# A change to a kernel

A Trainium2 kernel in raw Bass. Each change is traced through the code before it is run; then its result is given, and at the end why.

## The inputs

From the reference program:

~~~python
kernel_name = 'mk_gnn_preln_d4_gnn_r16_358d30'
~~~

The reference program's inputs, by name, type and shape:

~~~text
x: float32 [3125, 64]
src: int32 [100000]
dst: int32 [100000]
edge_attr_64: float32 [100000, 64]
L0_gnn_Ws: float32 [4, 64, 256]
L0_gnn_attn_l: float32 [4, 4, 64]
L0_gnn_attn_r: float32 [4, 4, 64]
L0_gnn_gat_bias: float32 [4, 256]
L0_gnn_h_bias: float32 [64]
L1_gnn_msg_W1: float32 [192, 128]
L1_gnn_msg_b1: float32 [128]
L1_gnn_msg_W2: float32 [128, 64]
L1_gnn_msg_b2: float32 [64]
L1_gnn_node_W1: float32 [128, 128]
L1_gnn_node_b1: float32 [128]
L1_gnn_node_W2: float32 [128, 64]
L1_gnn_node_b2: float32 [64]
L1_gnn_ln_scale: float32 [64]
L1_gnn_ln_offset: float32 [64]
L2_gnn_Wl: float32 [3, 64, 64]
L2_gnn_Wr: float32 [3, 64, 64]
L2_gnn_b: float32 [3, 64]
L2_gnn_gamma: float32 [3, 64]
L2_gnn_beta: float32 [3, 64]
L2_gnn_Wp: float32 [64, 192]
L2_gnn_bp: float32 [64]
L3_gnn_W: float32 [64, 64]
L3_gnn_b: float32 [64]
~~~

## The kernel

This version passes the check below. Parts that the changes do not touch are left out, as marked.

~~~python
from contextlib import ExitStack
import numpy as np
import concourse.bass as bass
from concourse import mybir
from concourse.alu_op_type import AluOpType as ALU
f32 = mybir.dt.float32
bf16 = mybir.dt.bfloat16
f16 = mybir.dt.float16
i32 = mybir.dt.int32
ACT = mybir.ActivationFunctionType
AX = mybir.AxisListType
N, E, D = 3125, 100000, 64
P = 125
T = N // P
GT = 5
NG = T // GT
ROWLEN = P
NROW = E // ROWLEN
HALF = NROW // 2
BLK = 4
NBLK = E // BLK
CH = 8
BPC = CH // BLK
HEADS = 4
L0, L2 = 4, 3
HID = 128
KEYCAP = 4095
KEYMUL = 4096
FAR = -1.0e30
MAXG = E // CH + (E // P) // CH + 3 * T + 2
AW = HEADS * (D + 1)
ROW0 = D + 1 + HEADS + 1
WIN = 784
WT, WP = 7, 112
BANK = 512
EXACT = 2048
RING = 5
PASSES = L2 + 1
def build(nc, x_in, src_in, dst_in, attr_in, W0, al0, ar0, gb0, hb0, mW1, mb1, mW2, mb2, nW1, nb1,
          nW2, nb2, lnS, lnO, Wl2, Wr2, b2_, gam2, bet2, Wp2, bp2, W3, b3, out):
    ctx = ExitStack()
    with ctx:
        def sb(name, shape, dt=f32):
            return ctx.enter_context(nc.sbuf_tensor(name, shape, dt))
        def pb(name, shape):
            return ctx.enter_context(nc.psum_tensor(name, shape, f32))
        def sem(name):
            return ctx.enter_context(nc.semaphore(name))
        def dram(name, shape, dt=f32):
            return nc.dram_tensor(name, shape, dt, kind="Internal").ap()
        starts_d = dram("starts_d", [N + 1], i32)
        keys_d = dram("keys_d", [N])
        meta_d = dram("meta_d", [N, 4], i32)
        rec_d = dram("rec_d", [MAXG, P, CH + BPC], i32)
        tab0_d = dram("tab0_d", [N + 1, ROW0])
        tab1_d = dram("tab1_d", [N + 1, HID + 1])
        tab2_d = dram("tab2_d", [N + 1, D])
        hist_d = dram("hist_d", [64 * 64, 1])
        cnt_d = dram("cnt_d", [L0 * WIN, N], f16)
        invd_d = dram("invd_d", [N])
        ident = sb("ident", [128, 128])
        ones = sb("ones", [1, 128])
        tail_end = sb("tail_end", [1, 1], i32)
        nodeid = sb("nodeid", [P, T])
        nodeid_i = sb("nodeid_i", [P, T], i32)
# ... lines 66 to 76 left out
        def share(part, parts, shape, dt=f32):
            words = int(np.prod(shape)) if dt in (f32, i32) else (int(np.prod(shape)) + 1) // 2
            lo = at[part]
            at[part] = lo + words
            assert at[part] <= 23620, (part, at[part])
            v = arena[0:parts, lo:lo + words]
            v = v if dt == f32 else v.bitcast(dt)[:, 0:int(np.prod(shape))]
            names = ["a", "b", "c"][:len(shape)]
            if len(shape) > 1:
                v = v.rearrange(f"p ({' '.join(names)}) -> p {' '.join(names)}", **dict(zip(names, shape)))
            return v
# ... lines 88 to 127 left out
        idx = sb("idx", [P, 2, CH + BPC], i32)
        rows = sb("rows", [P, 2, CH, HID + 1])
        zz = sb("zz", [P, CH + 1, HEADS])
        pz = sb("pz", [P, CH + 1, HEADS])
        pe = sb("pe", [P, CH + 1, HEADS])
        mnew = sb("mnew", [P, HEADS])
        acc = sb("acc", [P, HEADS, D + 1])
        prod = share("first", P, [CH, HEADS, D + 1])
        rsave = sb("rsave", [P, HEADS])
        ids8 = sb("ids8", [P, CH])
        wofs = sb("wofs", [P, 1])
        iota_w_i = share("first", P, [WIN], i32)
        iota_w = share("first", P, [WIN], f16)
# ... lines 141 to 164 left out
        OHC = NROW // T
# ... lines 166 to 202 left out
        WL = sb("WL", [D, L0 + 1, 2 * HEADS])
# ... lines 204 to 208 left out
        def bank(b, parts=128, n=1):
            return ps[0:parts, b * BANK:(b + n) * BANK]
        firsts_ps = bank(0, P, 2).rearrange("p (b c) -> p b c", b=2)[:, :, 0:HALF]
        acc_ps = bank(0, P)[:, 0:AW].rearrange("p (h d) -> p h d", h=HEADS)
        ctT_ps = bank(1, WP).bitcast(f16)[:, 0:WT * 128].rearrange("p (k c) -> p k c", k=WT)
        cnt_ps = bank(2, P, 2).rearrange("p (b c) -> p b c", b=2)[:, :, 0:WIN // 2]
# ... lines 215 to 269 left out
        s_rows = sem("rows_ready")
        s_free = sem("rows_free")
        s_z = sem("scores_ready")
        s_p = sem("probs_ready")
        s_u = sem("tile_sums_ready")
        s_uTp = sem("sums_transposed")
# ... lines 276 to 289 left out
        s_mm = sem("group_product_made")
        s_mms = sem("group_product_copied")
        s_mm2 = sem("group_second_product_made")
        s_mm2s = sem("group_second_product_used")
        s_bn = sem("features_centered")
        s_bns = sem("feature_deviation_made")
        s_scale = sem("feature_scale_made")
        s_hTall = sem("features_normed")
        s_stage = sem("layer_weights_staged")
        s_tab1 = sem("message_table_made")
        s_tab2 = sem("sum_tables_made")
        s_land1 = [sem(f"message_rows_landed{i}") for i in range(2)]
        s_at = sem("edge_features_staged")
        s_atTp = sem("edge_features_transposed")
        s_atT = sem("edge_transpose_copied")
        s_pre = sem("node_parts_staged")
        s_hidp = sem("hidden_made")
        s_hid = sem("hidden_rectified")
        s_msg = sem("messages_made")
        s_msgu = sem("messages_used")
        s_oh = sem("one_hots_made")
        s_hist = sem("counts_made")
        s_histo = sem("counts_summed")
        s_histst = sem("counts_stored")
        s_deg = sem("counts_gathered")
        s_srcc = sem("senders_loaded")
        s_out = sem("output_ready")
        s_own = sem("tile_begun")
        s_ones = sem("one_hots_of_chunk_made")
        s_prod = sem("weighted_rows_made")
        s_accp = sem("weighted_rows_summed")
        s_cnt = sem("window_counted")
        s_cntu = sem("one_hots_used")
        s_cb = sem("counts_copied")
        s_ctTp = sem("window_counts_transposed")
        s_ctT = sem("window_transpose_copied")
        s_cntst = sem("window_counts_stored")
        s_dense = sem("count_bound_made")
        s_invd = sem("inverse_degrees_made")
        s_invst = sem("inverse_degrees_stored")
        s_invb = sem("inverse_degrees_spread")
        s_parts = sem("feature_parts_made")
        s_ring = [sem(f"counts_landed{i}") for i in range(RING)]
        s_ringf = sem("counts_tile_used")
        s_aggp = sem("sums_in_psum")
        s_aggT = sem("sums_copied")
        s_fstart = sem("features_ready_to_transpose")
        s_trall = sem("features_transposed_all")
        s_hTc = sem("features_transpose_kept")
        s_y = sem("layer_product_made")
        s_yc = sem("layer_product_kept")
        s_back = sem("features_back_by_node")
        s_backc = sem("new_table_rows_copied")
        s_xd = sem("layer_added_to_x")
        s_aggtr = sem("gathered_sums_transposed")
        s_outst = sem("output_stored")
        MAXC = MAXG - 1
        def wait_reg(eng, sem_, value):
            eng.wait_ge(sem_, value).then_inc(s_gate, 1)
        def is_dense(eng):
            return eng.value_load(dense_i[0:1, 0:1], min_val=0, max_val=1)
        def chunk_range(eng, t):
            lo = eng.value_load(cs_i[0:1, bass.ds(t, 1)], min_val=0, max_val=MAXC)
            hi = eng.value_load(cs_i[0:1, bass.ds(t + 1, 1)], min_val=1, max_val=MAXC)
            return lo, hi
        def chunk_count(eng):
            return eng.value_load(cs_i[0:1, T:T + 1], min_val=2, max_val=MAXC)
        block = ctx.enter_context(nc.Block())
        @block.sync
        def _(eng):
            with nc.allow_non_contiguous_dma("the receivers of every 125th edge, and node records"):
                eng.dma_start(firsts_i[:, :], dst_in.rearrange("(k m) -> m k", m=ROWLEN)[0:1, :])\
                   .then_inc(s_first, 16)
                for l in range(L0):
                    eng.dma_start(W0k[:, l, :, :], W0[l].rearrange("k (h d) -> k h d", h=HEADS)).then_inc(s_w0, 16)
                    for hh in range(2):
                        eng.dma_start(W0s[hh * D:(hh + 1) * D, l, :, :],
                                      W0[l].rearrange("k (a b d) -> k b a d", a=2, b=2)[:, hh]).then_inc(s_w0, 16)
                eng.dma_start(alr[:, 0, :, :, :], al0.unsqueeze(0).to_broadcast([D, L0, HEADS, D])).then_inc(s_w0, 16)
                eng.dma_start(alr[:, 1, :, :, :], ar0.unsqueeze(0).to_broadcast([D, L0, HEADS, D])).then_inc(s_w0, 16)
# ... lines 370 to 406 left out
                eng.dma_start(tab0_d[N:N + 1, 0:D + 1], padrow[:, 0:D + 1]).then_inc(s_pad, 16)
                eng.dma_start(tab0_d[N:N + 1, D + 1:ROW0],
                              padrow[:, HID + 1:HID + 2 + HEADS]).then_inc(s_pad, 16)
                eng.dma_start(tab1_d[N:N + 1, :], padrow[:, 0:HID + 1]).then_inc(s_pad, 16)
# ... lines 411 to 420 left out
                def load_index(c, b):
                    eng.dma_start(idx[:, b, :], rec_d[bass.ds(c, 1)].rearrange("o p c -> (o p) c"))\
                       .then_inc(s_idx[b], 16)
                def relay_pass(k, landed, per_chunk):
                    with eng.Fori(0, pairs) as n:
                        following = eng.snap((n + 1) % pairs)
                        for b in range(2):
                            eng.wait_ge(landed[b], (k * pairs + n + 1) * 16 * per_chunk).then_inc(s_rows, 1)
                            load_index(following * 2 + b, b)
# ... lines 430 to 450 left out
        def _(eng):
# ... lines 452 to 500 left out
            def scatter_table(table, width, k):
                for t in range(T):
                    eng.indirect_dma_start(out=table, out_offset=bass.IndirectOffsetOnAxis(ap=perm[:, t:t + 1], axis=0),
                                           in_=tab[:, t, 0:width], in_offset=None).then_inc(s_tabst, 16)
                wait_reg(eng, s_tabst, (k + 1) * 16 * T)
            attr_blocks = attr_in.rearrange("(k m) d -> k (m d)", m=BLK)
            def gather_pass(k, table, width, landed, edges=False):
                with eng.Fori(0, pairs) as n:
                    for b in range(2):
                        eng.wait_ge(s_idx[b], (k * pairs + n + 1) * 16)
                        wait_reg(eng, s_free, (k * pairs + n) * 2 + b + 1)
                        for s in range(CH):
                            eng.indirect_dma_start(out=rows[:, b, s, 0:width], out_offset=None, in_=table,
                                                   in_offset=bass.IndirectOffsetOnAxis(ap=idx[:, b, s:s + 1], axis=0))\
                               .then_inc(landed[b], 16)
# ... lines 516 to 521 left out
            with eng.Fori(0, L0) as layer:
                wait_reg(eng, s_tabr, (layer + 1) * T)
                scatter_table(tab0_d, ROW0, layer)
                gather_pass(layer, tab0_d, ROW0, s_land)
            eng.wait_ge(s_tab1, 2)
            scatter_table(tab1_d, HID + 1, L0)
# ... lines 528 to 537 left out
                    for t in range(T):
                        b = t % RING
                        wait_reg(eng, s_ringf, layer * T + (t + 1))
                        eng.indirect_dma_start(out=cring[:, b, :], out_offset=None, in_=cnt_d,
                                               in_offset=bass.IndirectOffsetOnAxis(ap=perm[:, t:t + 1], axis=0))\
                           .then_inc(s_ring[b], 16)
            with eng.If(dense == 0):
                with eng.Fori(0, PASSES) as layer:
                    wait_reg(eng, s_tab2, layer + 1)
                    scatter_table(tab2_d, D, layer + (L0 + 1))
                    gather_pass(layer + (L0 + 1), tab2_d, D, s_land)
            eng.wait_ge(s_out, 1)
            for t in range(T):
                eng.indirect_dma_start(out=out, out_offset=bass.IndirectOffsetOnAxis(ap=perm[:, t:t + 1], axis=0),
                                       in_=x[:, t, :], in_offset=None).then_inc(s_outst, 16)
            eng.wait_ge(s_outst, 16 * T)
        @block.scalar
        def _(eng):
            def deviations(k):
                eng.wait_ge(s_var, k)
                eng.activation(std[:, :], stat[:, :], ACT.Sqrt).then_inc(s_std, 1)
            deviations(1)
            for g in range(NG):
                j = slice(g * GT, (g + 1) * GT)
                eng.wait_ge(s_itr, g + 1)
                eng.activation(tr5[0:D, :, :], tr_ps[0:D, :, 0:P], ACT.Copy).then_inc(s_itrs, 1)
                eng.wait_ge(s_imm, g + 1)
                eng.activation(tab[:, j, D + 1:D + 1 + HEADS], mm_ps[:, :, 0:HEADS], ACT.Copy)
                eng.activation(er[:, j, :], mm_ps[:, :, HEADS:2 * HEADS], ACT.Copy)
                eng.drain().then_inc(s_tabr, GT)
            def tile_rest(layer, t):
                done = layer * T + t + 1
                eng.wait_ge(s_hn, done)
                eng.activation(hs[:, :], hn_ps, ACT.Copy).then_inc(s_hs, 1)
                eng.activation(tab[:, bass.ds(t, 1), 0:D].rearrange("p o d -> p (o d)"), hn_ps, ACT.Copy)
                eng.wait_ge(s_hTp, done)
                eng.activation(hT[:, :], hT_ps, ACT.Copy).then_inc(s_hT, 1)
                eng.wait_ge(s_elr, done)
                eng.activation(tab[:, bass.ds(t, 1), D + 1:D + 1 + HEADS].rearrange("p o d -> p (o d)"),
                               elr_ps[:, 0:HEADS], ACT.Copy)
                eng.activation(er[:, bass.ds(t, 1), :].rearrange("p o d -> p (o d)"),
                               elr_ps[:, HEADS:2 * HEADS], ACT.Copy)
                eng.drain().then_inc(s_tabr, 1)
                eng.wait_ge(s_cntst, done * 16)
                eng.wait_ge(s_ctTp, done)
                eng.activation(ctT, ctT_ps[:, :, 0:P], ACT.Copy).then_inc(s_ctT, 1)
                eng.wait_ge(s_ctT, done)
                eng.dma_start(cnt_d[bass.ds(layer * WIN, WIN), bass.ds(t * P, P)].rearrange("(k p) i -> p k i", p=WP),
                              ctT).then_inc(s_cntst, 16)
            eng.wait_ge(s_cs, 1)
            chunks = chunk_count(eng)
            with eng.Fori(0, L0) as layer:
                with eng.Fori(0, T) as t:
                    lo, hi = chunk_range(eng, t)
                    done = layer * T + t + 1
                    eng.wait_ge(s_z, layer * chunks + lo + 1)
                    eng.activation(pe[:, :, :], pz[:, :, :], ACT.Exp).then_inc(s_p, 1)
                    with eng.If(t > 0):
                        tile_rest(layer, eng.snap((t + (T - 1)) % T))
                    with eng.Fori(lo + 1, hi) as c:
                        eng.wait_ge(s_z, layer * chunks + c + 1)
                        eng.activation(pe[:, :, :], pz[:, :, :], ACT.Exp).then_inc(s_p, 1)
                    eng.wait_ge(s_cnt, done)
                    eng.activation(cb.rearrange("p (b c) -> p b c", b=2), cnt_ps, ACT.Copy).then_inc(s_cb, 1)
                    eng.wait_ge(s_uTp, done)
                    eng.activation(uT[:, :, :], uT_ps, ACT.Copy).then_inc(s_uT, 1)
                tile_rest(layer, T - 1)
            eng.wait_ge(s_wTp, 1)
            eng.activation(wT[:, :, :], wT_ps, ACT.Copy).then_inc(s_wT, 1)
            deviations(2)
            for g in range(NG):
                j = slice(g * GT, (g + 1) * GT)
                eng.wait_ge(s_tr, g + 1)
                eng.activation(tr5[0:D, :, :], tr_ps[0:D, :, 0:P], ACT.Copy).then_inc(s_trs, 1)
                eng.wait_ge(s_mm, g + 1)
                eng.activation(tab[:, j, 0:HID], mm_ps, ACT.Copy).then_inc(s_mms, 1)
            eng.drain().then_inc(s_tab1, 1)
            with eng.Fori(0, T) as t:
                lo, hi = chunk_range(eng, t)
                with eng.Fori(lo, hi) as c:
                    eng.wait_ge(s_rows, chunks * L0 + c + 1)
                    eng.activation(at_s[:, :, :], attr[:, bass.ds(c % 2, 1), :, :].rearrange("p o s d -> p (o s) d"),
                                   ACT.Copy).then_inc(s_at, 1)
                    eng.wait_ge(s_atTp, c + 1)
                    eng.activation(atT[:, :, :], atT_ps, ACT.Copy).then_inc(s_atT, 1)
                    for q in range(2):
                        eng.wait_ge(s_hidp, c * 2 + q + 1)
                        eng.activation(hidT[:, q, :, :], hid_ps[q], ACT.Relu).then_inc(s_hid, 1)
            eng.wait_ge(s_w1, 16 * 13)
            for g in range(NG):
                eng.wait_ge(s_tr, NG + g + 1)
                eng.activation(tr5[:, :, :], tr_ps[:, :, 0:P], ACT.Copy).then_inc(s_trs, 1)
                eng.wait_ge(s_mm, NG + g + 1)
                eng.activation(zT5[:, :, :], mmT_ps[:, :, 0:P], ACT.Relu, bias=nb1c[:, 0:1]).then_inc(s_mms, 1)
            deviations(3)
            deviations(4)
            eng.wait_ge(s_trall, 1)
            eng.activation(hTall, tiles_ps[0:D, :, 0:P], ACT.Copy).then_inc(s_hTc, 1)
            dense = is_dense(eng)
            def gathered_sums(k):
                with eng.If(dense == 0):
                    eng.wait_ge(s_aggtr, k)
                    eng.activation(aggT[0:D, :].rearrange("p (t n) -> p t n", n=P), tiles_ps[0:D, :, 0:P], ACT.Copy)\
                       .then_inc(s_aggT, 1)
            with eng.Fori(0, L2) as layer:
# ... lines 643 to 648 left out
                eng.wait_ge(s_scale, layer + 1)
                eng.activation(hTall, yT, ACT.Relu, bias=bnst[:, 6:7], scale=bnst[:, 5:6]).then_inc(s_hTall, 1)
                eng.wait_ge(s_back, layer + 1)
                eng.activation(tab[:, :, 0:D], tiles_ps[0:P, :, 0:D], ACT.Copy).then_inc(s_backc, 1)
            deviations(5)
            eng.wait_ge(s_trall, 2)
            eng.activation(hTall, tiles_ps[0:D, :, 0:P], ACT.Copy).then_inc(s_hTc, 1)
            deviations(6)
            gathered_sums(PASSES)
        @block.tensor
        def _(eng):
            eng.wait_ge(s_firstf, 1)
            eng.wait_ge(s_const, 1)
            for b in range(2):
                last = eng.matmul(firsts_ps[:, b, :], ones[0:1, 0:P], firsts[0:1, b * HALF:(b + 1) * HALF],
                                  start=True, stop=True)
            last.then_inc(s_firstp, 1)
            eng.wait_ge(s_WL, 1)
            eng.wait_ge(s_h, 1)
            for g in range(NG):
                if g:
                    eng.wait_ge(s_tabr, g * GT)
                for j in range(GT):
                    last = eng.transpose(tr_ps[0:D, j, 0:P], h[:, g * GT + j, :], ident[0:P, 0:P])
                last.then_inc(s_itr, 1)
                eng.wait_ge(s_itrs, g + 1)
                for j in range(GT):
                    last = eng.matmul(mm_ps[:, j, 0:2 * HEADS], tr5[0:D, j, :], WL[:, 0, :], start=True, stop=True)
                last.then_inc(s_imm, 1)
            eng.wait_ge(s_cs, 1)
            chunks = chunk_count(eng)
            eng.wait_ge(s_tabr, T)
            def sum_chunk(c):
                wait_reg(eng, s_prod, c + 1)
                for k in range(CH):
                    last = eng.matmul(acc_ps, ident[0:P, 0:P], prod[:, k, :, :], start=(k == 0), stop=(k == CH - 1))
                last.then_inc(s_accp, 1)
                wait_reg(eng, s_ones, c + 1)
                for k in range(CH):
                    for b in range(2):
                        last = eng.matmul(cnt_ps[:, b, :], ident16[0:P, 0:P],
                                          onehot[:, k, b * (WIN // 2):(b + 1) * (WIN // 2)],
                                          start=False, stop=False, skip_group_check=True)
                last.then_inc(s_cntu, 1)
            def tile_rest(layer, t):
                done = layer * T + t + 1
                wait_reg(eng, s_uT, done)
                wl = W0s[:, bass.ds(layer, 1), :, :].rearrange("p o k d -> p (o k) d")
                eng.matmul(hn_ps, uT[:, 0, :], wl[:, 0, :], start=True, stop=False)
                eng.matmul(hn_ps, uT[:, 1, :], wl[:, 1, :], start=False, stop=False)
                eng.matmul(hn_ps, ident[0:P, 0:P], gbs[:, bass.ds(layer, 1), :].rearrange("p o d -> p (o d)"),
                           start=False, stop=True).then_inc(s_hn, 1)
                wait_reg(eng, s_hs, done)
                eng.transpose(hT_ps, hs[:, :], ident[0:P, 0:P]).then_inc(s_hTp, 1)
                wait_reg(eng, s_hT, done)
                eng.matmul(elr_ps, hT[:, :], WL[:, bass.ds(layer + 1, 1), :].rearrange("p o d -> p (o d)"),
                           start=True, stop=True).then_inc(s_elr, 1)
                wait_reg(eng, s_cb, done + 1)
                for k in range(WT):
                    last = eng.transpose(ctT_ps[:, k, 0:P], cb[:, k * WP:(k + 1) * WP], ident16[0:P, 0:P])
                last.then_inc(s_ctTp, 1)
            with eng.Fori(0, L0) as layer:
                with eng.Fori(0, T) as t:
                    done = layer * T + t + 1
                    lo, hi = chunk_range(eng, t)
                    wait_reg(eng, s_own, done)
                    own = tab[:, bass.ds(t, 1), 0:D + 1].to_broadcast([P, HEADS, D + 1])
                    eng.matmul(acc_ps, ident[0:P, 0:P], own, start=True, stop=True).then_inc(s_accp, 1)
                    wait_reg(eng, s_cb, done)
                    for b in range(2):
                        eng.matmul(cnt_ps[:, b, :], ident16[0:P, 0:P], zeros16[:, 0:WIN // 2], start=True, stop=False,
                                   skip_group_check=True)
                    with eng.If(t > 0):
                        tile_rest(layer, eng.snap((t + (T - 1)) % T))
                    with eng.Fori(lo, hi) as c:
                        sum_chunk(layer * chunks + c)
                    for b in range(2):
                        last = eng.matmul(cnt_ps[:, b, :], ident16[0:P, 0:P], zeros16[:, 0:WIN // 2], start=False, stop=True,
# ... lines 727 to 759 left out
            with eng.Fori(0, T) as t:
                lo, hi = chunk_range(eng, t)
                wait_reg(eng, s_oh, t + 1)
                for k in range(OHC):
                    last = eng.matmul(hist_ps, oh[:, 0, k, :], oh[:, 1, k, :], start=(k == 0), stop=(k == OHC - 1))
                last.then_inc(s_hist, 1)
                with eng.Fori(lo, hi) as c:
                    wait_reg(eng, s_at, c + 1)
                    for k in range(CH // 2):
# ... lines 769 to 801 left out
            def transpose_features(k):
                eng.wait_ge(s_h, 2 + k)
                for t in range(T):
                    last = eng.transpose(tiles_ps[0:D, t, 0:P], h[:, t, :], ident[0:P, 0:P])
                last.then_inc(s_trall, 1)
                eng.wait_ge(s_hTc, k)
# ... lines 808 to 859 left out
        def _(eng):
            V = nc.vector
# ... lines 862 to 878 left out
            for t in range(T):
                V.tensor_scalar(wide[:, 0:ROWLEN], drows[:, t, :], nodeid[:, t:t + 1], 0.0, ALU.is_lt, ALU.add,
                                accum_out=pf[0][:, t:t + 1])
                V.drain()
            V.scalar_tensor_tensor(pf[1][:, :], krow[:, :], float(ROWLEN), pf[0][:, :], ALU.mult, ALU.add)
            V.drain()
            V.tensor_copy(start_i[:, :], pf[1][:, :]).then_inc(s_start, 2)
# ... lines 886 to 891 left out
            V.drain()
            V.scalar_tensor_tensor(pf[4][:, :], pf[2][:, :], float(-BLK), pf[3][:, :], ALU.mult, ALU.add)
            V.drain()
            V.tensor_scalar(pi[1][:, :], pf[4][:, :], float(BLK - 1), None, ALU.add)
            V.drain()
            V.tensor_scalar(pi[2][:, :], pi[1][:, :], 2, None, ALU.logical_shift_right)
            V.drain()
            V.tensor_scalar(pf[0][:, :], pi[2][:, :], float(KEYCAP), float(KEYMUL), ALU.min, ALU.mult)
            V.tensor_scalar(pi[1][:, :], pi[2][:, :], 1.0, None, ALU.add)
            V.drain()
# ... lines 902 to 916 left out
            V.tensor_copy(perm[:, :], meta[:, :, 0]).then_inc(s_perm, 1)
            V.tensor_copy(tab[:, :, ROW0 - 1], meta[:, :, 0])
            V.tensor_scalar(pi[0][:, :], meta[:, :, 1], 2, None, ALU.logical_shift_right)
            V.tensor_copy(pf[1][:, :], meta[:, :, 1])
# ... lines 921 to 927 left out
            V.drain().then_inc(s_nch, 1)
            V.scalar_tensor_tensor(edge_cur[:, :, 1], edge_cur[:, :, 0], float(-BLK), pf[1][:, :], ALU.mult, ALU.add)
            V.scalar_tensor_tensor(edge_cur[:, :, 2], edge_cur[:, :, 0], float(-BLK), pf[2][:, :], ALU.mult, ALU.add)
            V.memset(cs_a[:, 0:1], 0.0)
            V.memset(cs_b[:, 0:1], 0.0)
# ... lines 933 to 951 left out
            V.drain().then_inc(s_cs, 1)
            chunks = chunk_count(eng)
            V.sem_inc(s_recfree, 2)
            with eng.Fori(0, T) as t:
                lo, hi = chunk_range(eng, t)
                V.tensor_copy(cur[:, :], edge_cur[:, bass.ds(t, 1), :].rearrange("p o c -> p (o c)"))
                with eng.Fori(lo, hi) as c:
                    bix = blk_ix[:, bass.ds(c % 2, 1), :].rearrange("p o c -> p (o c)")
                    raw = raw_src[:, bass.ds(c % 2, 1), :].rearrange("p o c -> p (o c)")
# ... lines 961 to 965 left out
                    V.drain()
                    V.scalar_tensor_tensor(vmask[:, 1, :], iota8[:, :], cur[:, 2:3], vmask[:, 0, :], ALU.is_lt, ALU.mult)
                    eng.wait_ge(s_recfree, c + 1)
                    wait_reg(eng, s_rawrdy, c + 1)
                    V.drain()
                    V.scalar_tensor_tensor(prod[:, 0, 0, 0:CH], raw, float(-N), vmask[:, 1, :], ALU.add, ALU.mult)
                    V.tensor_tensor(cur[:, :], cur[:, :], step3[:, :], ALU.add)
                    V.tensor_copy(rec[:, CH:CH + BPC], bix)
                    V.drain()
                    V.tensor_scalar(rec[:, 0:CH], prod[:, 0, 0, 0:CH], float(N), None, ALU.add)
                    V.drain().then_inc(s_recm, 1)
            eng.wait_ge(s_w0, 16 * (3 * L0 + 4))
            V.memset(WL[:, :, :], 0.0)
            V.drain()
            for k in range(2):
                for l in range(L0):
                    V.tensor_tensor(sq[0:D, 0:HEADS, :], W0k[:, l, :, :], alr[:, k, l, :, :], ALU.mult)
                    V.drain()
                    V.tensor_reduce(WL[:, l, k * HEADS:(k + 1) * HEADS], sq[0:D, 0:HEADS, :], AX.X, ALU.add)
# ... lines 985 to 987 left out
            def normed(k, inp, outp, relu):
                V.tensor_reduce(stat[:, :], inp[:, :, :], AX.X, ALU.add)
                V.drain()
                V.tensor_scalar(stat[:, :], stat[:, :], 1.0 / D, None, ALU.mult)
                V.drain()
                V.tensor_tensor(xc[:, :, :], inp[:, :, :], stat[:, :].unsqueeze(2).to_broadcast([P, T, D]), ALU.subtract)
                V.drain()
                V.tensor_tensor(sq[:, :, :], xc[:, :, :], xc[:, :, :], ALU.mult)
                V.drain()
                V.tensor_reduce(stat[:, :], sq[:, :, :], AX.X, ALU.add)
                V.drain()
                V.tensor_scalar(stat[:, :], stat[:, :], 1.0 / D, 1e-5, ALU.mult, ALU.add).then_inc(s_var, 1)
                eng.wait_ge(s_std, k)
                V.reciprocal(rstd[:, :], std[:, :])
                V.drain()
                V.tensor_tensor(sq[:, :, :], xc[:, :, :], rstd[:, :].unsqueeze(2).to_broadcast([P, T, D]), ALU.mult)
                V.drain()
                if relu:
                    V.tensor_scalar(outp[:, :, :], sq[:, :, :], 0.0, None, ALU.max)
                else:
                    V.tensor_copy(outp[:, :, :], sq[:, :, :])
                V.drain()
            eng.wait_ge(s_x, 16 * T)
            normed(1, x, h, True)
            V.tensor_copy(tab[:, :, 0:D], h[:, :, :])
            V.memset(tab[:, :, D:D + 1], 1.0)
            V.memset(wofs[:, :], 0.0)
            V.drain().then_inc(s_h, 1)
            V.sem_inc(s_free, 2)
            V.sem_inc(s_cntu, 1)
            V.sem_inc(s_cb, 1)
            V.sem_inc(s_cntst, 16)
            with eng.Fori(0, L0) as layer:
                wait_reg(eng, s_tabr, (layer + 1) * T)
                with eng.Fori(0, T) as t:
                    lo, hi = chunk_range(eng, t)
                    own = tab[:, bass.ds(t, 1), :].rearrange("p o c -> p (o c)")
                    er_t = er[:, bass.ds(t, 1), :].rearrange("p o c -> p (o c)")
                    V.drain()
                    V.tensor_tensor(mnew[:, :], own[:, D + 1:D + 1 + HEADS], er_t, ALU.add)
                    V.memset(acc[:, :, :], 0.0)
                    V.memset(rsave[:, :], 0.0)
                    V.drain().then_inc(s_own, 1)
                    V.scalar_tensor_tensor(zz[:, CH, :], mnew[:, :], 0.2, mnew[:, :], ALU.mult, ALU.max)
                    V.drain()
                    with eng.Fori(lo, hi) as c:
                        eng.wait_ge(s_rows, layer * chunks + c + 1)
                        R = rows[:, bass.ds(c % 2, 1), :, :].rearrange("p o s c -> p (o s) c")
                        V.tensor_tensor(zz[:, 0:CH, :], R[:, :, D + 1:D + 1 + HEADS],
                                        er_t.unsqueeze(1).to_broadcast([P, CH, HEADS]), ALU.add)
                        V.drain()
                        V.scalar_tensor_tensor(zz[:, 0:CH, :], zz[:, 0:CH, :], 0.2, zz[:, 0:CH, :], ALU.mult, ALU.max)
                        V.drain()
                        V.tensor_reduce(mnew[:, :], zz[:, :, :].rearrange("p s h -> p h s"), AX.X, ALU.max)
                        V.drain()
                        V.tensor_tensor(pz[:, :, :], zz[:, :, :], mnew[:, :].unsqueeze(1).to_broadcast([P, CH + 1, HEADS]),
                                        ALU.subtract).then_inc(s_z, 1)
                        V.drain()
                        V.tensor_copy(zz[:, CH, :], mnew[:, :])
                        eng.wait_ge(s_p, layer * chunks + c + 1)
                        V.tensor_tensor(acc[:, :, :], acc[:, :, :],
                                        rsave[:, :].unsqueeze(2).to_broadcast([P, HEADS, D + 1]), ALU.mult)
                        V.drain()
                        eng.wait_ge(s_accp, c + (layer * chunks + layer * T + t + 1))
                        V.tensor_tensor(acc[:, :, :], acc[:, :, :], acc_ps, ALU.add)
                        V.tensor_copy(rsave[:, :], pe[:, CH, :])
                        V.tensor_tensor(prod, R[:, :, 0:D + 1].unsqueeze(2).to_broadcast([P, CH, HEADS, D + 1]),
                                        pe[:, 0:CH, :].unsqueeze(3).to_broadcast([P, CH, HEADS, D + 1]), ALU.mult)
                        V.tensor_scalar(ids8[:, :], R[:, :, ROW0 - 1], wofs[:, 0:1], None, ALU.add).then_inc(s_free, 1)
                        V.drain().then_inc(s_prod, 1)
                        eng.wait_ge(s_cntu, c + (layer * chunks + 1))
                        for k in range(CH):
                            last = V.tensor_scalar(onehot[:, k, :], iota_w, ids8[:, k:k + 1], None, ALU.is_equal)
                        last.then_inc(s_ones, 1)
                    V.drain()
                    V.tensor_tensor(acc[:, :, :], acc[:, :, :],
                                    rsave[:, :].unsqueeze(2).to_broadcast([P, HEADS, D + 1]), ALU.mult)
                    V.drain()
                    eng.wait_ge(s_accp, hi + (layer * chunks + layer * T + t + 1))
                    V.tensor_tensor(acc[:, :, :], acc[:, :, :], acc_ps, ALU.add)
                    V.drain()
                    V.reciprocal(rden[:, :], acc[:, :, D])
                    V.drain()
                    V.tensor_tensor(u[:, :, :], acc[:, :, 0:D], rden[:, :].unsqueeze(2).to_broadcast([P, HEADS, D]),
                                    ALU.mult).then_inc(s_u, 1)
                V.tensor_scalar(wofs[:, :], wofs[:, :], float(-WIN), None, ALU.add)
                V.drain()
            eng.wait_ge(s_tabr, (L0 + 1) * T)
            V.tensor_tensor(x[:, :, :], x[:, :, :], tab[:, :, 0:D], ALU.add)
            V.drain()
            V.tensor_tensor(x[:, :, :], x[:, :, :], hbb[:, :].unsqueeze(1).to_broadcast([P, T, D]), ALU.add)
            V.drain()
            normed(2, x, h, True)
            V.tensor_copy(cat[:, :, 0:D], h[:, :, :])
            V.memset(tab[:, :, HID:HID + 1], 1.0)
            V.drain().then_inc(s_h, 1)
            eng.wait_ge(s_w1, 16 * 13)
            for g in range(NG):
                j = slice(g * GT, (g + 1) * GT)
                eng.wait_ge(s_mm2, g + 1)
                V.tensor_tensor(Bn[:, j, :], mm2_ps, b1b[:, :].unsqueeze(1).to_broadcast([P, GT, HID]), ALU.add)\
                 .then_inc(s_mm2s, 1)
            eng.wait_ge(s_srcc, 16)
            V.tensor_scalar(hilo_i[:, 0, :], srcs_i[:, :], 6, None, ALU.logical_shift_right)
# ... lines 1092 to 1096 left out
            with eng.Fori(0, T) as t:
                lo, hi = chunk_range(eng, t)
                hl = hilo[:, :, bass.ds(t * OHC, OHC)]
                for k in range(2):
# ... lines 1101 to 1105 left out
                with eng.Fori(lo, hi) as c:
                    wait_reg(eng, s_rows, chunks * L0 + c + 1)
                    R = rows[:, bass.ds(c % 2, 1), :, :].rearrange("p o s c -> p (o s) c")
                    for q in range(2):
# ... lines 1110 to 1112 left out
                    V.drain()
                    eng.wait_ge(s_at, c + 1).then_inc(s_free, 1)
                    for q in range(2):
                        eng.wait_ge(s_msg, c * 2 + q + 1)
# ... lines 1117 to 1119 left out
                        V.scalar_tensor_tensor(msgs[:, q, :, :], msgs[:, q, :, :], 0.0,
                                               real[:, q::2].unsqueeze(2).to_broadcast([P, CH // 2, D]), ALU.max, ALU.mult)
                    V.drain()
                    V.tensor_reduce(msum[:, :], msgs[:, :, :, :].rearrange("p q k d -> p d (q k)"), AX.X, ALU.add)
# ... lines 1124 to 1138 left out
            normed(3, y, y, False)
            V.tensor_tensor(y[:, :, :], y[:, :, :], lnSb[:, :].unsqueeze(1).to_broadcast([P, T, D]), ALU.mult)
            V.tensor_tensor(x[:, :, :], x[:, :, :], h[:, :, :], ALU.add)
            V.drain()
# ... lines 1143 to 1157 left out
            def sum_pass(k):
                with eng.Fori(0, T) as t:
                    lo, hi = chunk_range(eng, t)
                    V.memset(macc[:, :], 0.0)
                    with eng.Fori(lo, hi) as c:
                        eng.wait_ge(s_rows, chunks * k + c + 1)
                        R = rows[:, bass.ds(c % 2, 1), :, :].rearrange("p o s c -> p (o s) c")
                        V.tensor_reduce(msum[:, :], R[:, :, 0:D].rearrange("p s d -> p d s"), AX.X, ALU.add)\
                         .then_inc(s_free, 1)
                        V.drain()
                        V.tensor_tensor(macc[:, :], macc[:, :], msum[:, :], ALU.add)
# ... lines 1169 to 1173 left out
            def sums(k, scaled):
                with eng.If(dense == 1):
# ... lines 1176 to 1184 left out
                    if scaled:
                        V.tensor_tensor(aggT, allT_ps, invd_b, ALU.mult).then_inc(s_aggT, 1)
                    else:
                        V.tensor_copy(aggT, allT_ps).then_inc(s_aggT, 1)
                with eng.If(dense == 0):
                    V.memset(aggT[D:2 * D, :], 0.0)
                    sum_pass(k + (L0 + 1))
                    if scaled:
                        V.tensor_tensor(agg[:, :, :], agg[:, :, :], invd[:, :].unsqueeze(2).to_broadcast([P, T, D]),
                                        ALU.mult)
                    V.drain().then_inc(s_parts, 1)
            eng.wait_ge(s_invb, 16)
            with eng.Fori(0, L2) as layer:
# ... lines 1198 to 1206 left out
                V.drain()
                V.tensor_scalar(bnst[:, 0:1], bnst[:, 0:1], 1.0 / N, None, ALU.mult)
                V.drain()
                V.tensor_scalar(yT[:, :, :], yT[:, :, :], bnst[:, 0:1], None, ALU.subtract)
                V.drain()
                V.tensor_tensor_reduce(out=aggT[0:D, :], in0=yT[:, :, :].rearrange("p t n -> p (t n)"),
                                       in1=yT[:, :, :].rearrange("p t n -> p (t n)"), scale=1.0, scalar=0.0,
                                       op0=ALU.mult, op1=ALU.add, accum_out=bnst[:, 3:4])
                V.drain()
                V.tensor_scalar(bnst[:, 1:2], bnst[:, 3:4], 1.0 / N, 1e-5, ALU.mult, ALU.add).then_inc(s_bn, 1)
                eng.wait_ge(s_bns, layer + 1)
                V.reciprocal(bnst[:, 7:8], bnst[:, 2:3])
                V.drain()
                V.tensor_tensor(bnst[:, 5:6], bnst[:, 7:8], bnc[:, 1, bass.ds(layer, 1)], ALU.mult)
                V.tensor_copy(bnst[:, 6:7], bnc[:, 2, bass.ds(layer, 1)])
                V.drain().then_inc(s_scale, 1)
# ... lines 1223 to 1238 left out
            V.drain()
            V.tensor_tensor(tab[:, :, 0:D], y[:, :, :], dinv[:, :].unsqueeze(2).to_broadcast([P, T, D]), ALU.mult)
            V.tensor_scalar(stat[:, :], deg[:, :], 1.0, None, ALU.add)
            V.drain().then_inc(s_tab2, 1)
            V.reciprocal(rstd[:, :], stat[:, :])
            V.drain()
            V.tensor_tensor(rstd[:, :], rstd[:, :], dinv[:, :], ALU.mult)
            V.drain()
            sums(L2, False)
            eng.wait_ge(s_y, L2 + 2)
            V.tensor_tensor(y[:, :, :], tab[:, :, 0:D], tiles64_ps, ALU.add)
            V.drain()
            V.tensor_tensor(y[:, :, :], y[:, :, :], rstd[:, :].unsqueeze(2).to_broadcast([P, T, D]), ALU.mult)
            V.drain()
            V.tensor_tensor(x[:, :, :], x[:, :, :], y[:, :, :], ALU.add).then_inc(s_out, 1)
_INS = ['x', 'src', 'dst', 'edge_attr_64', 'L0_gnn_Ws', 'L0_gnn_attn_l', 'L0_gnn_attn_r', 'L0_gnn_gat_bias',
# ... lines 1255 to 1257 left out
def kernel(**inputs):
# ... lines 1259 to 1262 left out
    for name in _INS:
        a = np.ascontiguousarray(inputs[name])
        arrays[f"in_{name}_dram"] = a
        args.append(nc.dram_tensor(f"in_{name}_dram", a.shape, mybir.dt.from_np(a.dtype), kind="ExternalInput").ap())
    args.append(nc.dram_tensor("out_0_dram", [N, D], f32, kind="ExternalOutput").ap())
# ... lines 1268 to 1271 left out
~~~

## The check

Each version is built for the chip and then run in the instruction-level simulator with its race detector on. The run must end, and the outputs must be finite and agree with the reference within bounds. A version can fail by a data race, a semaphore race, a deadlock, NaN or inf, wrong values, a read of memory that it has not written, or a refusal by the build. The simulator fills memory that was never written with NaN and refuses most reads of bytes that still belong to an earlier tile. The race detector takes semaphore waits and drains, with what follows from them, as order. Queue order serves between TensorE's matmuls and transposes, except in the row-tile case below; on another engine it does not order a compute instruction's write after an earlier compute instruction's read, whatever the distance. It also counts as data races, when nothing orders them, two engines on one PSUM bank and 32-partition quadrant, reads included; two matmuls from different row tiles of one tiling mode into one bank and quadrant; and two Pool instructions in which different Q7 cores both read or both write the same 16 partitions, the cores being counted from each operand's start partition. A wait on an engine's compute instruction covers its earlier compute instructions. Most reads of SBUF or PSUM bytes last written under another tensor's name are refused, padding included.

## Change 1, to the kernel above

~~~diff
--- before.py
+++ after.py
@@ -32,6 +32,7 @@
 ROW0 = D + 1 + HEADS + 1
 WIN = 784
 WT, WP = 7, 112
+ASL = 2
 BANK = 512
 EXACT = 2048
 RING = 5
@@ -317,6 +318,7 @@
         s_own = sem("tile_begun")
         s_ones = sem("one_hots_of_chunk_made")
         s_prod = sem("weighted_rows_made")
+        s_proda = sem("last_slots_weighted")
         s_accp = sem("weighted_rows_summed")
         s_cnt = sem("window_counted")
         s_cntu = sem("one_hots_used")
@@ -565,6 +567,17 @@
                 eng.activation(tab[:, j, D + 1:D + 1 + HEADS], mm_ps[:, :, 0:HEADS], ACT.Copy)
                 eng.activation(er[:, j, :], mm_ps[:, :, HEADS:2 * HEADS], ACT.Copy)
                 eng.drain().then_inc(s_tabr, GT)
+            def exp_chunk(layer, t, c):
+                eng.wait_ge(s_z, layer * chunks + c + 1)
+                eng.activation(pe[:, :, :], pz[:, :, :], ACT.Exp)
+                eng.drain().then_inc(s_p, 1)
+                eng.wait_ge(s_accp, c + (layer * chunks + layer * T + t + 1))
+                for s in range(CH - ASL, CH):
+                    for hh in range(HEADS):
+                        last = eng.activation(prod[:, s, hh, :],
+                                              rows[:, bass.ds(c % 2, 1), s, 0:D + 1].rearrange("p o c -> p (o c)"),
+                                              ACT.Copy, scale=pe[:, s, hh:hh + 1])
+                last.then_inc(s_proda, 1)
             def tile_rest(layer, t):
                 done = layer * T + t + 1
                 eng.wait_ge(s_hn, done)
@@ -590,13 +603,11 @@
                 with eng.Fori(0, T) as t:
                     lo, hi = chunk_range(eng, t)
                     done = layer * T + t + 1
-                    eng.wait_ge(s_z, layer * chunks + lo + 1)
-                    eng.activation(pe[:, :, :], pz[:, :, :], ACT.Exp).then_inc(s_p, 1)
+                    exp_chunk(layer, t, lo)
                     with eng.If(t > 0):
                         tile_rest(layer, eng.snap((t + (T - 1)) % T))
                     with eng.Fori(lo + 1, hi) as c:
-                        eng.wait_ge(s_z, layer * chunks + c + 1)
-                        eng.activation(pe[:, :, :], pz[:, :, :], ACT.Exp).then_inc(s_p, 1)
+                        exp_chunk(layer, t, c)
                     eng.wait_ge(s_cnt, done)
                     eng.activation(cb.rearrange("p (b c) -> p b c", b=2), cnt_ps, ACT.Copy).then_inc(s_cb, 1)
                     eng.wait_ge(s_uTp, done)
@@ -681,6 +692,8 @@
             def sum_chunk(c):
                 wait_reg(eng, s_prod, c + 1)
                 for k in range(CH):
+                    if k == CH - ASL:
+                        wait_reg(eng, s_proda, c + 1)
                     last = eng.matmul(acc_ps, ident[0:P, 0:P], prod[:, k, :, :], start=(k == 0), stop=(k == CH - 1))
                 last.then_inc(s_accp, 1)
                 wait_reg(eng, s_ones, c + 1)
@@ -1036,28 +1049,31 @@
                         V.tensor_tensor(zz[:, 0:CH, :], R[:, :, D + 1:D + 1 + HEADS],
                                         er_t.unsqueeze(1).to_broadcast([P, CH, HEADS]), ALU.add)
                         V.drain()
+                        V.tensor_tensor(acc[:, :, :], acc[:, :, :],
+                                        rsave[:, :].unsqueeze(2).to_broadcast([P, HEADS, D + 1]), ALU.mult)
+                        V.tensor_scalar(ids8[:, :], R[:, :, ROW0 - 1], wofs[:, 0:1], None, ALU.add)
                         V.scalar_tensor_tensor(zz[:, 0:CH, :], zz[:, 0:CH, :], 0.2, zz[:, 0:CH, :], ALU.mult, ALU.max)
                         V.drain()
                         V.tensor_reduce(mnew[:, :], zz[:, :, :].rearrange("p s h -> p h s"), AX.X, ALU.max)
                         V.drain()
                         V.tensor_tensor(pz[:, :, :], zz[:, :, :], mnew[:, :].unsqueeze(1).to_broadcast([P, CH + 1, HEADS]),
                                         ALU.subtract).then_inc(s_z, 1)
-                        V.drain()
-                        V.tensor_copy(zz[:, CH, :], mnew[:, :])
-                        eng.wait_ge(s_p, layer * chunks + c + 1)
-                        V.tensor_tensor(acc[:, :, :], acc[:, :, :],
-                                        rsave[:, :].unsqueeze(2).to_broadcast([P, HEADS, D + 1]), ALU.mult)
-                        V.drain()
                         eng.wait_ge(s_accp, c + (layer * chunks + layer * T + t + 1))
                         V.tensor_tensor(acc[:, :, :], acc[:, :, :], acc_ps, ALU.add)
+                        eng.wait_ge(s_p, layer * chunks + c + 1)
                         V.tensor_copy(rsave[:, :], pe[:, CH, :])
-                        V.tensor_tensor(prod, R[:, :, 0:D + 1].unsqueeze(2).to_broadcast([P, CH, HEADS, D + 1]),
-                                        pe[:, 0:CH, :].unsqueeze(3).to_broadcast([P, CH, HEADS, D + 1]), ALU.mult)
-                        V.tensor_scalar(ids8[:, :], R[:, :, ROW0 - 1], wofs[:, 0:1], None, ALU.add).then_inc(s_free, 1)
-                        V.drain().then_inc(s_prod, 1)
+                        V.tensor_copy(zz[:, CH, :], mnew[:, :])
+                        V.tensor_tensor(prod[:, 0:CH - ASL],
+                                        R[:, 0:CH - ASL, 0:D + 1].unsqueeze(2).to_broadcast([P, CH - ASL, HEADS, D + 1]),
+                                        pe[:, 0:CH - ASL, :].unsqueeze(3).to_broadcast([P, CH - ASL, HEADS, D + 1]), ALU.mult)\
+                         .then_inc(s_prod, 1)
                         eng.wait_ge(s_cntu, c + (layer * chunks + 1))
                         for k in range(CH):
+                            if k == 2:
+                                eng.wait_ge(s_proda, layer * chunks + c + 1)
                             last = V.tensor_scalar(onehot[:, k, :], iota_w, ids8[:, k:k + 1], None, ALU.is_equal)
+                            if k == 2:
+                                last.then_inc(s_free, 1)
                         last.then_inc(s_ones, 1)
                     V.drain()
                     V.tensor_tensor(acc[:, :, :], acc[:, :, :],
~~~

### Trace

1. The diff, hunk by hunk.
- `ASL = 2`: with `CH = 8`, slots 6 and 7.
- New semaphore `s_proda`.
- Scalar `exp_chunk`: Exp into `pe`, a drain that increments `s_p`, a wait on `s_accp`, eight Copy activations that read `rows` and `pe` and write `prod[:, 6:8]`, then `s_proda`.
- The two Exp sites call `exp_chunk`; the first call stands before `tile_rest(layer, t-1)`.
- Tensor `sum_chunk`: a wait on `s_proda` before matmul k = 6.
- Vector chunk loop: the `acc *= rsave` multiply and `ids8` move up; two drains go; the `s_accp` wait precedes the `s_p` wait; `prod[:, 0:6]` carries `s_prod`; `s_free` moves to one-hot k = 2, behind a wait on `s_proda`.

2. Counts of `s_accp`. Tensor adds 1 per tile (`own` matmul) and 1 per `sum_chunk`. Write g = layer*chunks + c. The value g + layer*T + t + 1 is g chunk sums plus the own matmuls up to tile t. Take tiles of two chunks as an example: tile 0 has c = 0, 1 and tile 1 has c = 2, 3. At c = 0 the wait is 1 (own of tile 0). At c = 1 it is 2 (sum of chunk 0). At t = 1, c = 2 it is 4 (own, sum 0, sum 1, own of tile 1). At the last chunk of layer 3 it is (4*chunks - 1) + 100, which is every own matmul and all sums but the last. Scalar uses the expression that vector uses, and only tensor increments, in queue order.

3. Does the new scalar wait on `s_accp` close a cycle at c = lo, ahead of scalar's `tile_rest`? The wait needs the own matmul of tile t. On tensor it comes after `wait_reg(eng, s_own, done)` and before `wait_reg(eng, s_cb, done)` and `tile_rest`. Vector raises `s_own` at the top of tile t. Tensor's earlier work for tile t-1 needs scalar's `cb` and `uT` copies at most, and these precede `exp_chunk(layer, t, lo)`. The tail of tensor's tile (lines 727 to 759) is left out. From the printed lines the own matmul is reachable, so scalar passes.

4. Does vector's `s_proda` wait or tensor's close a cycle? For chunk lo, scalar raises `s_proda` before `tile_rest`, needing only `s_z` and step 3. For c > lo, scalar needs the sum of c-1, which needs `s_prod` and `s_proda` of c-1, both already given. Tensor's `tile_rest(t-1)` waits on `s_uT`, `s_hs`, `s_hT`, `s_cb`, all from scalar, with no vector instruction of chunk lo involved. Vector's `s_accp` wait for c needs the sum of c-1, whose `s_prod` vector raised a trip earlier. `s_proda` reaches g + 1 once per chunk, since lo and lo+1..hi-1 each call `exp_chunk` once. No cycle is found.

5. `prod[:, 6:8]`, scalar write against tensor's read of chunk g-1: the `s_accp` wait of step 2 covers the last matmul of that sum. Tensor's read of chunk g sits behind `wait_reg(eng, s_proda, c + 1)` at k = 6, and the increment is on the last activation, which covers the earlier seven. Vector writes slots 0 to 5, disjoint bytes, behind its own `s_accp` wait. The earlier use `prod[:, 0, 0, 0:CH]` is slot 0 on vector.

6. `rows`. Does scalar read slot c % 2 after it has landed? Scalar waits `s_z` ≥ g + 1, raised by vector after `eng.wait_ge(s_rows, layer * chunks + c + 1)`, so the order follows. Can the gather overwrite it early? The gather of chunk g+2 waits `s_free` ≥ g + 3, which is the initial 2 plus the increment of chunk g. That increment rides on one-hot k = 2, after `eng.wait_ge(s_proda, ...)`, and covers vector's earlier reads of `R`. One increment per chunk remains; k = 2 and k = 7 are different instructions, so each carries one semaphore.

7. `pe` and `pz`. Scalar reads `pe` as a scale after `eng.drain().then_inc(s_p, 1)`. The next Exp overwrites `pe` on the same engine after those reads: is that ordered? Exp of g+1 waits `s_z` ≥ g + 2, raised by vector after it waited `s_proda` ≥ g + 1. That chain orders it, across tiles too. Vector's reads of `pe` precede drains and the same `s_z`. Vector rewrites `pz` at g+1 after its `s_p` wait of g.

8. The removed drain after the `pz` subtract. `V.tensor_copy(zz[:, CH, :], mnew[:, :])` writes bytes that the subtract reads. It now follows `eng.wait_ge(s_p, ...)`, which follows scalar's wait on `s_z`, raised by that subtract. The next read of `zz[:, CH]` is the reduce, two drains later; `mnew` is rewritten after those drains, or after the drains at the tile's end.

9. `acc` and `rsave`. The multiply at c follows the first drain of the trip, so the add and the `rsave` copy of c-1 are complete. Two drains lie between multiply and add. The `rsave` copy writes after the multiply's read with the same drains between. At c = lo the memsets are drained by `V.drain().then_inc(s_own, 1)`. `rsave` still holds the factor of chunk c-1 at the multiply, so the values are unchanged.

10. `acc_ps`, bank 0. `s_prod` is on the `prod` instruction, after the add that reads `acc_ps`, so it covers that read before tensor's `start=True` matmul. After the loop, the last add precedes `V.drain().then_inc(s_own, 1)`. Scalar adds no PSUM access.

11. `ids8`. The write follows the first drain, so the one-hots of c-1 have finished reading. Two drains precede the new reads. `wofs` changes at the layer's end behind drains. The removed `s_prod` drain guarded `ids8` on vector; `onehot` keeps its `s_cntu` wait.

12. Legality. The activation has an fp32 SBUF input [125, 65] with a register offset, an fp32 [125, 1] scale and an SBUF output. The Trainium skill's "ScalarE: Activation LUTs" states that scale may be a per-partition pointer operand and that copy is in every table set, so no set is missing beside Exp. It does not say whether the build accepts Copy with a pointer scale. Register use of the added `c % 2` and wait expressions cannot be counted from the printed lines. The product `pe * row` is one fp32 rounding with zero bias, as on vector.

13. Weighing. Every new cross-engine access has a closing wait, and no cycle shows. The riskiest new access is scalar's read of `rows[:, c % 2, 6:8]` against the next gather, closed by `eng.wait_ge(s_proda, layer * chunks + c + 1)` before the `s_free` increment. What remains possible is a refusal of the scaled Copy or of registers, then an objection to the second waiter on `s_accp`. The forecast is a pass.

Verdict before the run: it passes the check (chance of passing: 73 in 100).

### Result

The version passed the check.

## Why change 1 passed

A near version failed with a data race:

~~~text
RaceCondition: Single-core race (core 0)
WRITE(zz) without proper synchronization with prior op READ(zz) which is DVE instruction #1018, but this WRITE is only synchronized with DVE instructions through #1017.
Prior Instruction I-3575 : DVE TensorTensor out=[dt.float32@pz_set:[[36, 125], [1, 36]]] in=[dt.float32@zz_set:[[36, 125], [1, 36]], dt.float32@mnew_set:[[4, 125], [0, 9], [1, 4]]] op=AluOpType.subtract  update:S[scores_ready]++1
Current Instruction I-3595 : DVE TensorCopy out=[dt.float32@zz_set+32:[[36, 125], [1, 4]]] in=[dt.float32@mnew_set:[[4, 125], [1, 4]]] 
~~~

From that version to this one:

~~~diff
--- before.py
+++ after.py
@@ -1049,7 +1049,8 @@
                         V.tensor_tensor(zz[:, 0:CH, :], R[:, :, D + 1:D + 1 + HEADS],
                                         er_t.unsqueeze(1).to_broadcast([P, CH, HEADS]), ALU.add)
+                        V.drain()
                         V.tensor_tensor(acc[:, :, :], acc[:, :, :],
                                         rsave[:, :].unsqueeze(2).to_broadcast([P, HEADS, D + 1]), ALU.mult)
-                        V.drain()
+                        V.tensor_scalar(ids8[:, :], R[:, :, ROW0 - 1], wofs[:, 0:1], None, ALU.add)
                         V.scalar_tensor_tensor(zz[:, 0:CH, :], zz[:, 0:CH, :], 0.2, zz[:, 0:CH, :], ALU.mult, ALU.max)
                         V.drain()
@@ -1060,8 +1061,7 @@
                         eng.wait_ge(s_accp, c + (layer * chunks + layer * T + t + 1))
                         V.tensor_tensor(acc[:, :, :], acc[:, :, :], acc_ps, ALU.add)
-                        V.tensor_scalar(ids8[:, :], R[:, :, ROW0 - 1], wofs[:, 0:1], None, ALU.add)
-                        V.tensor_copy(zz[:, CH, :], mnew[:, :])
                         eng.wait_ge(s_p, layer * chunks + c + 1)
                         V.tensor_copy(rsave[:, :], pe[:, CH, :])
+                        V.tensor_copy(zz[:, CH, :], mnew[:, :])
                         V.tensor_tensor(prod[:, 0:CH - ASL],
                                         R[:, 0:CH - ASL, 0:D + 1].unsqueeze(2).to_broadcast([P, CH - ASL, HEADS, D + 1]),
@@ -1070,7 +1070,9 @@
                         eng.wait_ge(s_cntu, c + (layer * chunks + 1))
                         for k in range(CH):
+                            if k == 2:
+                                eng.wait_ge(s_proda, layer * chunks + c + 1)
                             last = V.tensor_scalar(onehot[:, k, :], iota_w, ids8[:, k:k + 1], None, ALU.is_equal)
-                            if k == 1:
-                                eng.wait_ge(s_proda, layer * chunks + c + 1).then_inc(s_free, 1)
+                            if k == 2:
+                                last.then_inc(s_free, 1)
                         last.then_inc(s_ones, 1)
                     V.drain()
~~~

The weak place is the drain that change 1 removes after the `pz` subtract. That subtract reads all of `zz`, and `V.tensor_copy(zz[:, CH, :], mnew[:, :])` overwrites part of it on the same engine: `zz_set+32` in the message is `CH` × `HEADS` = 32. The rule comes from the check's statement: on VectorE queue order does not order a write after an earlier read, while a wait, with what follows from it, does.

In the original kernel `V.drain()` stood between the two. In the passing version the copy follows `eng.wait_ge(s_p, layer * chunks + c + 1)`. Scalar raises `s_p` after its wait on `s_z`, and the subtract itself raises `s_z`, so the read is complete.

The near version had the copy above that wait. Its message names the pair: I-3595 writes `zz`, I-3575 reads it, and the write is synchronized through #1017, one short of #1018. The `s_accp` wait in between cannot help: none of the tensor work that it counts has waited, directly or through another engine, for the `s_z` that the subtract raises.

The Trainium skill's "VectorE: DVE Perf Modes" reports stale data for an unguarded same-engine read after a write; it does not say whether a write after a read harms a chip. That is not run, and the simulator pass settles nothing there.

The trace in hindsight. Step 8 decided it: it placed the `zz[:, CH, :]` copy behind the `s_p` wait and followed the chain back to the subtract's `s_z`, the pair in the near version's message. Step 13 ranked the `rows` read as riskiest instead; no run shows that wait removed. Step 1 miscounts: three drains leave the vector chunk loop, after the `pz` subtract, after the `acc` multiply, and the one that raised `s_prod`, which step 11 treats. Step 3's "at most" is too narrow: tensor's loop trip for tile t-1 also waits on `s_hs` and `s_hT` of tile t-2 and on `s_proda`, which scalar likewise raises before `exp_chunk(layer, t, lo)`. Step 4 is wrong that no vector instruction of chunk lo is involved: scalar reaches its `tile_rest` only after `exp_chunk` has waited on `s_z` of chunk lo, but vector's subtract raises that ahead of its own `s_accp` wait, so no cycle follows. None of these slips changes the verdict.

Step 3 rested on tensor's left-out tile tail, and step 6 on a partly left-out `gather_pass`. The result settles, for the build and simulator, the doubts of steps 12 and 13: Copy with a pointer scale, register use, and the second waiter on `s_accp` were all accepted.

To carry over. When a drain is removed or instructions are reordered inside a VectorE loop, list each write to bytes that an earlier instruction of that engine reads, and check that a drain or a wait whose chain leads back to that reader stands before the write. A wait that merely sits in between, on work released earlier, does not count.
